# A change to a kernel

A Trainium2 kernel in raw Bass. Each change is traced through the code before it is run; then its result is given, and at the end why.

## The inputs

From the reference program:

~~~python
kernel_name = 'mk_xattn_ffn_d1_seqx_r8_b8fdf1'
~~~

The reference program's inputs, by name, type and shape:

~~~text
x: float32 [64, 64, 128]
ctx_1024: float32 [64, 64, 128]
L0_xattn_Wq: float32 [128, 128]
L0_xattn_bq: float32 [128]
L0_xattn_Wkv: float32 [256, 128]
L0_xattn_bkv: float32 [256]
L0_xattn_q_gamma: float32 [8]
L0_xattn_k_gamma: float32 [8]
L0_ffn_w1: float32 [128, 512]
L0_ffn_b1: float32 [512]
L0_ffn_w2: float32 [512, 128]
L0_ffn_b2: float32 [128]
~~~

## The kernel

This version passes the check below. Parts that the changes do not touch are left out, as marked.

~~~python
from contextlib import ExitStack
import numpy as np
import concourse.bass as bass
from concourse import mybir
F32 = mybir.dt.float32
F16 = mybir.dt.float16
I32 = mybir.dt.int32
ALU = mybir.AluOpType
ACT = mybir.ActivationFunctionType
AX = mybir.AxisListType
P = 128
BATCH, SEQ, DIM = 64, 64, 128
TOKENS = BATCH * SEQ
HEADS, DH = 16, 8
FF = 512
TILES = TOKENS // P
STEPS = TILES // 2
PAIRS = HEADS // 2
ROWS = 32
KT = HEADS * ROWS // P
SIDE = 2 * HEADS * ROWS
K_BASE = SIDE + ROWS
VW = 16
VB = 5
GT = 4
GROUPS = TILES // GT
GTOK = GT * P
CH = FF // P
UNITS = 2
# ... lines 30 to 32 left out
RC = 4 * HEADS + 4
LN_EPS = 1e-5
# ... lines 35 to 38 left out
def xattn_ffn(nc, x_d, ctx_d, wq_d, bq_d, wkv_d, bkv_d, gq_d, gk_d, w1_d, b1_d, w2_d, b2_d, out_d):
    x_tok = x_d.rearrange("b n d -> (b n) d").rearrange("(t p) d -> p t d", p=P)
    c_tok = ctx_d.rearrange("b n d -> (b n) d").rearrange("(t p) d -> p t d", p=P)
# ... lines 42 to 47 stand in the diff
        return not isinstance(n, int) or 0 <= n < count
    ctx = ExitStack()
    with ctx:
        def sb(name, shape, dt=F32):
            return ctx.enter_context(nc.sbuf_tensor(name, shape, dt))
        def ps(name, shape, dt=F32):
            return ctx.enter_context(nc.psum_tensor(name, shape, dt))
        ident = sb("ident", [P, P])
        ident16 = sb("ident16", [P, P], F16)
        pick16 = sb("pick16", [P, P], F16)
        minus_half = sb("minus_half", [P, 4])
        rms_eps = sb("rms_eps", [P, 1])
# ... lines 60 to 64 left out
        wq_c = sb("wq_c", [P, DIM])
        wkv_raw = sb("wkv_raw", [P, 2, DIM])
        wqT = sb("wqT", [P, DIM])
        wqgT = sb("wqgT", [P, DIM])
# ... lines 69 to 74 stand in the diff
        gqk = sb("gqk", [P, DH])
        w1 = sb("w1", [P, FF])
        w1_last = sb("w1_last", [P, FF])
        w2 = sb("w2", [P, CH, DIM])
        B_K, B_2, B_END = 0, DIM, 2 * DIM
        BR = 96
        b_rows = sb("b_rows", [BR, B_END])
        b_rest = sb("b_rest", [BR, B_END])
        b_parts = sb("b_parts", [P, B_END], F16)
        one_row = sb("one_row", [1, P])
        x_all = sb("x_all", [P, TOKENS])
        c_in = [sb(f"c_in{k}", [P, 2, DIM]) for k in range(2)]
        stats = [sb(f"stats{k}", [P, 4, 3]) for k in range(2)]
        stats_guard = sb("stats_guard", [P, 6])
        moments = sb("moments", [P, 1, 2])
        var_eps = sb("var_eps", [P, 4])
        rstd = [sb(f"rstd{k}", [P, 4]) for k in range(2)]
        xn2_all = sb("xn2_all", [P, TOKENS])
        xn = sb("xn", [P, 2, DIM])
        xcT = sb("xcT", [P, 2, 2, P])
        qk_sq = sb("qk_sq", [P, 2, 2, DIM])
        ms = sb("ms", [P, RC])
        ms_ln = sb("ms_ln", [P, RC])
        rms_inv = sb("rms_inv", [P, RC])
        qk_hat = sb("qk_hat", [P, 2, 2, DIM])
        parts = [sb(f"parts{k}", [P, 2 * K_BASE + 32], F16) for k in range(2)]
        def side(buf, which):
            return parts[buf][:, K_BASE * which:K_BASE * which + SIDE]
        def slot(buf, which, n):
            return side(buf, which).rearrange("p (g s d) -> p g s d", s=4, d=DH)[:, :, n, :]
# ... lines 105 to 109 left out
        partsT = [sb(f"partsT{buf}", [P, 2, 2, KT, P], F16) for buf in range(2)]
# ... lines 111 to 114 left out
        den_inv = sb("den_inv", [P, 2 * HEADS])
# ... lines 116 to 118 left out
        minus_max = sb("minus_max", [P, TILES * HEADS], F16)
        row_max = sb("row_max", [P, 4, KT])
# ... lines 121 to 126 stand in the diff
        frac = [sb(f"frac{u}", [P, UW], I32) for u in range(UNITS)]
        g_lo = [sb(f"g_lo{k}", [P, UW]) for k in range(3)]
        y_raw = [sb(f"y_raw{u}", [P, UW]) for u in range(UNITS)]
        act_q = [sb(f"act_q{u}", [P, UW // GTOK, GTOK]) for u in range(UNITS)]
        banks_p = ps("banks_p", [P, 2048])
        bank_in = banks_p[:, 0:512]
        bank_x = banks_p[:, 512:1024]
        bank_qk = banks_p[:, 1024:1536]
        bank_o = banks_p[:, 1536:2048]
        g_hi = banks_p[:, 512:1536]
        qg_k = banks_p[:, 768:1792].rearrange("p (w r) -> p w r", w=2)[:, :, 0:2 * DIM]
        bank_turn = bank_o.bitcast(F16)
# ... lines 139 to 152 stand in the diff
            actq0_used ff_proj ffr_ready y_ready y_stored tail_sum tail_act tail_proj tail_rounded tail_ready""".split()
        S = {n: ctx.enter_context(nc.semaphore(n)) for n in names}
        def wait(eng, name, value):
            if not isinstance(value, int) or value > 0:
                eng.wait_ge(S[name], value)
        def wait_alone(eng, name, value):
            wait(eng, name, value)
            if not isinstance(value, int):
# ... lines 161 to 166 stand in the diff
            with eng.If(bits > SAFE_BITS):
                if before is not None:
# ... lines 169 to 171 left out
                eng.wait_ge(S["g_done"], TILES + 1)
        def tok(step_or_group, tile, tiles_per):
            return bass.ds((step_or_group * tiles_per + tile) * P, P)
        @block.sync
        def _(sp):
            def load_x(s):
                wait(sp, "x_loaded", s * 16)
                sp.dma_start(x_all[:, bass.ds(s * 2 * P, 2 * P)].rearrange("p (t d) -> p t d", t=2),
                             x_tok[:, bass.ds(s * 2, 2), :]).then_inc(S["x_loaded"], 16)
            def load_c(s, par):
                wait(sp, "c_loaded", s * 16)
# ... lines 183 to 191 stand in the diff
            sp.dma_start(b_rows[:, B_2:B_END], b2_d.unsqueeze(0).to_broadcast([BR, DIM])).then_inc(S["b2_loaded"], 16)
            load_x(2)
            load_x(3)
            def guard(t):
                sp.wait_ge(S["g_done"], t + 1)
                sp.dma_start(x_guard[:], x_tok[:, t, :]).then_inc(S["g_loaded"], 16)
                sp.dma_start(c_guard[:], c_tok[:, t, :]).then_inc(S["g_loaded"], 16)
            def turn_parts(s):
                sp.wait_ge(S["hi_ready"], s + 1)
                sp.wait_ge(S["shift_ready"], s + 1)
                sp.wait_ge(S["lo_ready"], s + 1)
                wait(sp, "scores_ready", 4 * (s - 1))
# ... lines 204 to 211 stand in the diff
                if runs(s + 4, STEPS):
                    load_x(s + 4)
                if s == 3:
                    sp.dma_start(w1[:], w1_d).then_inc(S["ffw_loaded"], 16)
                if s == 4:
                    sp.dma_start(w1_last[:], w1_d[DIM - 1:DIM, :].to_broadcast([P, FF])).then_inc(S["ffw_loaded"], 16)
# ... lines 218 to 234 left out
        def _(pool):
# ... lines 236 to 238 left out
            g.affine_select(out=ident[:], in_=ident[:], compare_op=ALU.not_equal, fill=1.0, base=0,
                            pattern=[[-1, P]], channel_multiplier=1).then_inc(S["identity_ready"], 1)
            g.memset(minus_half[:], -0.5).then_inc(S["consts_set"], 1)
            pool.wait_ge(S["consts_set"], 1)
            for k in range(2):
                g.memset(v_blk[k][:], 0.0).then_inc(S["v_cleared"], 1)
            pool.wait_ge(S["v_cleared"], 2)
            pool.wait_ge(S["v_template"], 3)
# ... lines 247 to 254 stand in the diff
                st, rs = stats[i % 2], rstd[i % 2]
                if first:
# ... lines 257 to 285 stand in the diff
                wait(pool, f"parts_t{s % 2}", 32 * (s // 2))
                g.tensor_copy(slot(s % 2, 0, 3)[:, :, 0].rearrange("p (t k i) -> p t k i", t=2, i=4),
                              minus_max[:, s * 2 * HEADS:(s + 1) * 2 * HEADS].rearrange("p (t i k) -> p t k i", t=2, i=4)).then_inc(S["shift_ready"], 1)
            def lows(s):
                wait(pool, "hi_ready", s + 1)
                wait(pool, f"parts_t{s % 2}", 32 * (s // 2))
                g.tensor_tensor(low_slot[s % 2], qk_hat[:].rearrange("p w t (h d) -> p w (t h) d", d=DH), high_slots[s % 2][:, :, :, 0, :],
                                ALU.subtract).then_inc(S["lo_ready"], 1)
            def residual(s):
                wait(pool, "attn_ready", s + 1)
                xs = x_all[:, bass.ds(s * 2 * P, 2 * P)]
                g.tensor_tensor(xs, xs, attn[:], ALU.add).then_inc(S["x1_ready"], 1)
# ... lines 298 to 303 stand in the diff
                if runs(i - 3, STEPS) and i >= STEPS - 2:
                    residual(i - 3)
# ... lines 306 to 325 stand in the diff
                wait(pool, "slope_done", n + 1)
                if gr + 1 < GROUPS:
# ... lines 328 to 330 left out
                g.tensor_tensor(y_raw[u][:], g_lo[n % 3][:], y_raw[u][:], ALU.add).then_inc(S[f"gelu{u}_done"], 1)
            step(STEPS + 1)
            for gr in range(GROUPS - 1):
                f_interpolate(gr, 0)
                if gr == 0:
                    step(STEPS + 2)
                f_interpolate(gr, 1)
            f_interpolate(GROUPS - 1, 0)
        @block.scalar
        def _(act):
# ... lines 341 to 347 stand in the diff
                    act.wait_ge(S["v_template"], 3)
                a.activation(v_blk[k][:].rearrange("p b q h e -> p (b q) (h e)"),
                             v_blank[:].unsqueeze(1).to_broadcast([P, 4 * PAIRS, 2 * VW]), ACT.Copy).then_inc(S["v_blanked"], 1)
            def copy_in(s):
                wait(act, "in_t", s + 1)
                wait(act, "v_proj", s)
                a.activation(xcT[:].rearrange("p a t n -> p (a t n)"), bank_in, ACT.Copy).then_inc(S["in_t_copied"], 1)
            def square(s):
                wait(act, "qk_proj", s + 1)
                wait(act, "ms_ready", s)
                a.activation(qk_sq[:].rearrange("p w t d -> p (w t d)"), bank_qk, ACT.Square).then_inc(S["qk_squared"], 1)
            def rms(s):
                wait(act, "ms_ready", s + 1)
                cols = 4 * HEADS
                if with_rms(s - 2):
                    cols = RC if s >= 5 else RC - 2
                    wait(act, "ln_var", s + 2)
                a.activation(ms_ln[:, 0:cols], ms[:, 0:cols], ACT.Ln, bias=rms_eps[:], scale=1.0 / DH).then_inc(S["ms_logged"], 1)
# ... lines 366 to 372 stand in the diff
                wait(act, "pv_done", s + 1)
                wait(act, "out_back", s)
                a.activation(outT[:].rearrange("p t g n -> p (t g n)"), bank_o, ACT.Copy).then_inc(S["outT_copied"], 1)
# ... lines 376 to 379 left out
            def step(i):
                if runs(i - 1, STEPS):
                    exps(i - 1, 0)
                    exps(i - 1, 1)
                if runs(i + 2, STEPS):
                    copy_in(i + 2)
                if runs(i - 1, STEPS):
                    exps(i - 1, 2)
                if runs(i - 2, STEPS):
                    copy_outT(i - 2)
                if runs(i - 1, STEPS):
                    exps(i - 1, 3)
                if runs(i + 2, STEPS):
# ... lines 393 to 417 stand in the diff
                wait(act, "x2_t", gr + 1)
                wait(act, "h_proj", UNITS * (gr - 1))
                a.activation(x2T[gr % 2][:], bank_in, ACT.Copy, scale=FIX).then_inc(S["x2_t_copied"], 1)
# ... lines 421 to 440 left out
            def unit(stage, n):
                if n < UNITS * GROUPS:
                    stage(n // UNITS, n % UNITS)
# ... lines 444 to 480 left out
        def _(dve):
# ... lines 482 to 499 left out
            for buf in range(2):
                v.memset(slot(buf, 1, 3)[:, :, 0], 1.0).then_inc(S["parts_zeroed"], 1)
            dve.wait_ge(S["pick_set"], 1)
            for part in range(3):
                v.memset(pick16[32 * part:32 * part + 1, :], 1.0).then_inc(S["consts_ready"], 1)
            v.memset(minus_max[:], 0.0).then_inc(S["g_done"], 1)
            def by_token(s):
# ... lines 507 to 518 stand in the diff
                v.tensor_reduce(ms[:, 0:4 * HEADS], qk_sq[:].rearrange("p w t (h d) -> p (w t h) d", d=DH), AX.X, ALU.add).then_inc(S["ms_ready"], 1)
            def normalise(s):
                wait(dve, "rms_ready", s + 1)
# ... lines 522 to 527 left out
            def highs(s):
                wait(dve, "qk_normed", s + 1)
                wait(dve, f"parts_t{s % 2}", 32 * (s // 2))
                hat = qk_hat[:].rearrange("p w t (h d) -> p w (t h) d", d=DH)
                v.tensor_copy(high_slots[s % 2], hat.unsqueeze(3).to_broadcast([P, 2, 2 * HEADS, 2, DH])).then_inc(S["hi_ready"], 1)
            def bias_v(s):
# ... lines 534 to 539 left out
                for half in range(2):
                    rows = slice(64 * half, 64 * half + 64)
# ... lines 542 to 545 left out
            def heads_out(s):
# ... lines 547 to 551 left out
                v.tensor_tensor(attn[:].rearrange("p (c d) -> p c d", d=DH), o[:, :, 0:DH],
                                den_inv[:].unsqueeze(2).to_broadcast([P, 2 * HEADS, DH]), ALU.mult).then_inc(S["attn_ready"], 1)
            def step(i):
                if runs(i + 1, STEPS):
                    normalise(i + 1)
                    highs(i + 1)
                if runs(i - 3, STEPS):
# ... lines 559 to 578 stand in the diff
            for gg in range(2):
                v.tensor_copy(wqT[:].rearrange("p (g f i d) -> p g i f d", g=2, f=2, d=DH)[:, gg],
                              bank_x[:, 64 * gg:64 * gg + 64].rearrange("p (i f d) -> p i f d", f=2, d=DH)).then_inc(S["wq_ready"], 1)
            done = 8
            def setup(instruction, then=True):
                nonlocal done
# ... lines 585 to 605 left out
            v.tensor_reduce(bound_sq[:], gqk_sq[:], AX.X, ALU.max).then_inc(S["bound_sq_ready"], 1)
# ... lines 607 to 613 left out
            for half in range(2):
                rows = slice(64 * half, 64 * half + 64)
                for gg in range(2):
                    setup(v.tensor_copy(bv_rep[rows, :, gg, :], kv[rows, 8 * gg + half:8 * gg + 8:2, :, 1]), then=False)
            dve.wait_ge(S["bk_ready"], 2)
            dve.wait_ge(S["setup_dve"], done)
            def guard(t):
                dve.wait_ge(S["g_loaded"], 2 * 16 * t + 32)
# ... lines 622 to 638 stand in the diff
                                    banks_s[j][:].rearrange("p (i k n) -> p i k n", i=2, n=64)[:, :, 0:KT, :],
                                    AX.X, ALU.max).then_inc(S["g_max"], 1)
                dve.wait_ge(S["g_max"], 2 * t + 2)
                v.tensor_scalar(minus_max[:, bass.ds(t * HEADS, HEADS)], row_max[:].rearrange("p i k -> p (i k)"),
                                -1.0, LOWEST_SHIFT, ALU.mult, ALU.max).then_inc(S["g_done"], 1)
# ... lines 644 to 651 left out
            for stage in range(2, 5):
                bias_parts(slice(0, B_END), stage, "b_ready")
            for i in range(1, STEPS - 2):
                step(i)
                if i == 7:
                    dve.wait_ge(S["ffw_loaded"], 16 * 3)
                    v.tensor_tensor(w1[:], w1[:], w1_last[:], ALU.subtract).then_inc(S["ffn_ready"], 1)
# ... lines 659 to 664 stand in the diff
            def f_segment(gr, u):
                n = UNITS * gr + u
# ... lines 667 to 690 left out
            def f_out(gr):
                wait(dve, "ffr_ready", gr + 1)
                xs = x_all[:, gr * GTOK:(gr + 1) * GTOK]
                v.scalar_tensor_tensor(xs, bank_o, ROUND / FIX, xs, ALU.subtract, ALU.add).then_inc(S["y_ready"], 1)
            def group(gr):
                f_rise(gr, 0)
                f_slope(gr, 0)
                if gr >= 1:
# ... lines 699 to 704 stand in the diff
                if gr == 0:
                    heads_out(STEPS - 1)
# ... lines 707 to 713 left out
                    ln2_statistics(STEPS - 1)
            round_first(0)
# ... lines 716 to 730 stand in the diff
            lo = g_lo[(UNITS * GROUPS - 1) % 3]
            dve.wait_ge(S["slope_done"], UNITS * GROUPS)
            dve.wait_ge(S["ff_proj"], last)
            for c in range(2):
                cols = slice(GTOK * c, GTOK * c + GTOK)
                v.tensor_tensor(y_raw[1][:, cols], lo[:, cols], y_raw[1][:, cols], ALU.add).then_inc(S["tail_sum"], 1)
# ... lines 737 to 741 left out
            for half in range(2):
                dve.wait_ge(S["tail_rounded"], half + 1)
                xs = x_all[:, last * GTOK + 2 * DIM * half:last * GTOK + 2 * DIM * half + 2 * DIM]
                v.scalar_tensor_tensor(xs, banks_s[0][:, GTOK * half:GTOK * half + 2 * DIM], ROUND / FIX, xs,
                                       ALU.subtract, ALU.add).then_inc(S["tail_ready"], 1)
        @block.tensor
        def _(pe):
            t_ = nc.tensor
            pe.wait_ge(S["identity_ready"], 1)
# ... lines 751 to 765 stand in the diff
            def transpose_in(s):
                wait(pe, "c_loaded", (s + 1) * 16)
                wait(pe, "in_t_copied", s)
# ... lines 769 to 799 stand in the diff
                    for half in range(2):
                        w = wvT[:, half, :, :, :].rearrange("p i g d -> p (i g d)")
                        last = t_.matmul(bank_x[64 * half:64 * half + 64, 64 * b:64 * b + 64],
                                         xcT[:, 1, b // 2, 64 * (b % 2):64 * (b % 2) + 64], w, start=True, stop=True)
                last.then_inc(S["v_proj"], 1)
            def scores(s, t):
                wait(pe, f"parts_t{s % 2}", 32 * (s // 2 + 1))
                for i in range(4):
                    if t == 0:
                        wait(pe, "probs_ready", 4 * s + i - 3)
                    rg = slice(ROWS * i, ROWS * i + ROWS)
                    for k in range(KT):
                        half, gg = k % 2, k // 2
                        for b in range(2):
                            cols, c0 = slice(64 * b, 64 * b + 64), (2 * t + gg) * P + 64 * b
                            last = t_.matmul(bank_s(i)[64 * half:64 * half + 64, c0:c0 + 64],
# ... lines 816 to 819 left out
            def times_v(s, t):
# ... lines 821 to 824 left out
                for gg in range(2):
                    for b in range(2):
                        for i in range(4):
                            c0 = (2 * t + gg) * P + 64 * b
                            last = t_.matmul(bank_o[ROWS * i:ROWS * i + ROWS, c0:c0 + 64],
# ... lines 830 to 834 left out
            def out_back(s):
                wait(pe, "outT_copied", s + 1)
                for a in range(4):
                    last = t_.transpose(bank_o[:, P * a:P * a + P], outT[:, a // 2, a % 2, :], ident[:])
                last.then_inc(S["out_back"], 1)
            def step(i):
                for t in range(2):
                    if runs(i - 1, STEPS):
                        scores(i - 1, t)
                if runs(i + 2, STEPS):
                    transpose_in(i + 2)
                for t in range(2):
                    if runs(i - 2, STEPS):
                        times_v(i - 2, t)
                if runs(i + 2, STEPS):
# ... lines 850 to 876 stand in the diff
                    rg = slice(ROWS * i, ROWS * i + ROWS)
# ... lines 878 to 887 stand in the diff
                wait(pe, "xn2_ready", 4 * (gr + 1))
                if gr == 0:
                    pe.wait_ge(S["in_t_copied"], STEPS)
                wait(pe, "x2_t_copied", gr)
                for t in range(GT):
                    last = t_.transpose(bank_in[:, P * t:P * t + P], xn2_all[:, (GT * gr + t) * P:(GT * gr + t + 1) * P], ident[:])
                last.then_inc(S["x2_t"], 1)
            def hidden(gr, u):
# ... lines 896 to 898 left out
                for c in range(CH // UNITS):
                    f0 = P * (CH // UNITS * u + c)
                    last = t_.matmul(banks_s[u][:, GTOK * c:GTOK * (c + 1)], w1[:, f0:f0 + P], x2T[gr % 2][:], start=True, stop=True)
                last.then_inc(S["h_proj"], 1)
            def down(gr, u):
# ... lines 904 to 910 left out
                for t in range(GT):
                    out = bank_o[:, DIM * t:DIM * t + DIM]
                    for c in range(CH // UNITS):
                        last = t_.matmul(out, act_q[u][:, c, P * t:P * t + P], w2[:, CH // UNITS * u + c, :],
# ... lines 915 to 1002 left out
~~~

## The check

Each version is built for the chip and then run in the instruction-level simulator with its race detector on. The run must end, and the outputs must be finite and agree with the reference within bounds. A version can fail by a data race, a semaphore race, a deadlock, NaN or inf, wrong values, a read of memory that it has not written, or a refusal by the build. The simulator fills memory that was never written with NaN and refuses most reads of bytes that still belong to an earlier tile. The race detector takes semaphore waits and drains, with what follows from them, as order. Queue order serves between TensorE's matmuls and transposes, except in the row-tile case below; on another engine it does not order a compute instruction's write after an earlier compute instruction's read, whatever the distance. It also counts as data races, when nothing orders them, two engines on one PSUM bank and 32-partition quadrant, reads included; two matmuls from different row tiles of one tiling mode into one bank and quadrant; and two Pool instructions in which different Q7 cores both read or both write the same 16 partitions, the cores being counted from each operand's start partition. A wait on an engine's compute instruction covers its earlier compute instructions. Most reads of SBUF or PSUM bytes last written under another tensor's name are refused, padding included.

## Change 1, to the kernel above

~~~diff
--- before.py
+++ after.py
@@ -42,6 +42,8 @@
     out_tok = out_d.rearrange("b n d -> (b n) d").rearrange("(t p) d -> p t d", p=P)
     wkv_v = wkv_d.rearrange("(c p) i -> p c i", p=P)
     w2_v = w2_d.rearrange("(c p) d -> p c d", p=P)
+    def powers(i):
+        return i + 4 if i < 1 else i + 4 - (STEPS - 3)
     def with_rms(i):
         return 1 <= i <= STEPS - 3
     def runs(n, count):
@@ -69,6 +71,8 @@
         wkT = sb("wkT", [P, HEADS, DH])
         wvT = sb("wvT", [P, 2, 4, 2, DH])
         bkv_rep = sb("bkv_rep", [P, 2 * DIM])
+        bkv_row = sb("bkv_row", [1, 2 * DIM])
+        bk_row = sb("bk_row", [1, DIM])
         bv_rep = sb("bv_rep", [P, 4, 2, DH])
         gq_rep = sb("gq_rep", [P, DH])
         gk_rep = sb("gk_rep", [P, DH])
@@ -121,6 +125,16 @@
         x_guard = sb("x_guard", [P, DIM])
         c_guard = sb("c_guard", [P, DIM])
         xn_guard = sb("xn_guard", [P, 1, DIM])
+        g_var_eps = sb("g_var_eps", [P, 1])
+        g_rstd = sb("g_rstd", [P, 1])
+        g_xcT = sb("g_xcT", [P, 2, P])
+        g_sq = sb("g_sq", [P, 2, DIM])
+        g_ms = sb("g_ms", [P, 2 * HEADS])
+        g_ms_ln = sb("g_ms_ln", [P, 2 * HEADS])
+        g_rms_inv = sb("g_rms_inv", [P, 2 * HEADS])
+        g_hat = sb("g_hat", [P, 2, DIM])
+        g_parts = sb("g_parts", [P, 2, SIDE // 2], F16)
+        g_partsT = sb("g_partsT", [P, 2, KT, P], F16)
         x2T = [sb(f"x2T{k}", [P, GTOK]) for k in range(2)]
         hz = [sb(f"hz{u}", [P, UW]) for u in range(UNITS)]
         seg0 = [sb(f"seg0{u}", [P, UW]) for u in range(UNITS)]
@@ -139,14 +153,17 @@
         banks_s = [ps(f"banks_s{t}", [P, 1024]) for t in range(2)]
         def bank_s(i):
             return banks_s[i // 2][:, 512 * (i % 2):512 * (i % 2 + 1)]
-        names = """wq_loaded wkv_loaded bq_loaded gammas_loaded bkv_loaded b2_loaded ffw_loaded b1_loaded identity_set identity_ready consts_set consts_ready
-            pick_set one_set b_zeroed v_template v_cleared v_ones v_blanked parts_zeroed parts_cleared wq_centred wq_transposed wkv_transposed wq_ready wqg_ready w_ready setup_dve
-            gqk_ready bk_ready b_ready ffn_ready
-            x_loaded c_loaded c_free ln_stats ln_var ln_rstd xn_ready
+        g_in = bank_s(0)[:, 256:512]
+        g_q = bank_s(1)[:, 256:384]
+        g_qk = bank_s(2)[:, 256:512]
+        names = """wq_loaded wkv_loaded bq_loaded gammas_loaded bkv_row_loaded bkv_loaded b2_loaded ffw_loaded b1_loaded identity_set identity_ready consts_set consts_ready
+            pick_set one_set b_zeroed v_template v_cleared v_ones v_blanked parts_zeroed g_cleared wq_centred wq_transposed wkv_transposed wq_ready wqg_ready w_ready w_ready_act setup_dve
+            gqk_ready bk_row_ready bk_ready b_ready ffn_ready
+            x_loaded c_loaded c_free ln_stats ln_var ln_rstd xn_centred xn_first xn_ready
             in_t in_t_copied qk_proj qk_squared ms_ready ms_logged rms_ready qk_normed
             hi_ready shift_ready lo_ready parts_t0 parts_t1 scores_ready probs_ready v_proj v_evac
             pv_done outT_copied out_back den_ready attn_ready x1_ready
-            bound_sq_ready g_done g_loaded g_stats g_moments g_var g_rstd g_xn g_in_t g_in_copied
+            bound_sq_ready g_done g_loaded g_stats g_moments g_var g_rstd g_centred g_xn g_in_t g_in_copied
             g_qk g_squared g_ms g_logged g_rms g_normed  g_high g_parts_t g_parts_copied g_scores g_max
             ln2_stats xn2_ready x2_t x2_t_copied hz_first h_proj hz_ready
             seg_ready frac_ready glo_ready ghi_ready rise_ready slope_done gelu0_done gelu1_done actq0_ready actq1_ready
@@ -161,6 +178,8 @@
                 eng.nop(nofuse=True)
         block = ctx.enter_context(nc.Block())
         SAFE_BITS = int(np.float32((SAFE_SCORE / DH) ** 2).view(np.int32))
+        def kvT(gg):
+            return (bank_qk, bank_o)[gg][:, 0:DIM].rearrange("p (h d e) -> p h d e", d=DH, e=2)
         def guarded(eng, tile_stages, before=None):
             eng.wait_ge(S["bound_sq_ready"], 1)
             bits = eng.value_load(bound_sq[0:1, 0:1].bitcast(I32))
@@ -183,9 +202,9 @@
                 wait(sp, "c_free", s * 16 if not isinstance(s, int) or s > 1 else 0)
                 sp.dma_start(c_in[par][:], c_tok[:, bass.ds(s * 2, 2), :]).then_inc(S["c_loaded"], 16)
             load_x(0)
+            sp.dma_start(wq_c[:, DIM - 1:DIM], bq_d.unsqueeze(1)).then_inc(S["bq_loaded"], 16)
             load_c(0, 0)
-            for dst, src in ((gq_rep[:], gq_d), (gk_rep[:], gk_d)):
-                sp.dma_start(dst, src.unsqueeze(0).to_broadcast([P, DH])).then_inc(S["gammas_loaded"], 16)
+            sp.dma_start(bkv_row[:], bkv_d.unsqueeze(0)).then_inc(S["bkv_row_loaded"], 16)
             sp.dma_start(bkv_rep[:], bkv_d.unsqueeze(0).to_broadcast([P, 2 * DIM])).then_inc(S["bkv_loaded"], 16)
             load_x(1)
             load_c(1, 1)
@@ -204,8 +223,8 @@
                 for which in range(2):
                     sp.dma_start_transpose(partsT[s % 2][:, which, :, :, :].rearrange("p t k n -> p (t k) n"),
                                            side(s % 2, which)).then_inc(S[f"parts_t{s % 2}"], 16)
+            load_c(2, 0)
             guarded(sp, guard)
-            load_c(2, 0)
             for s in range(STEPS):
                 if runs(s + 3, STEPS):
                     load_c(s + 3, (s + 1) % 2)
@@ -247,8 +266,16 @@
             for k in range(2):
                 g.tensor_copy(v_blk[k][:].rearrange("p b q h e -> p (b q) h e")[:, :, :, DH],
                               v_blank[:].rearrange("p (h e) -> p h e", e=VW)[:, :, DH].unsqueeze(1).to_broadcast([P, 4 * PAIRS, 2])).then_inc(S["v_ones"], 1)
-            def unit(out, x, mean, by, done):
-                g.tensor_scalar(out[:, 0:DIM - 1], x[:, 0:DIM - 1], mean, by, ALU.subtract, ALU.mult).then_inc(S[done], 1)
+            def centre(out, x, mean, n, done):
+                return g.tensor_tensor(out[:, :, 0:DIM - 1], x.rearrange("p (t d) -> p t d", t=n)[:, :, 0:DIM - 1],
+                                       mean.to_broadcast([P, n, DIM - 1]), ALU.subtract).then_inc(S[done], 1)
+            def scale(out, by, n, done):
+                return g.tensor_tensor(out[:, :, 0:DIM - 1], out[:, :, 0:DIM - 1],
+                                       by.unsqueeze(2).to_broadcast([P, n, DIM - 1]), ALU.mult).then_inc(S[done], 1)
+            def centre_x(s):
+                wait(pool, "ln_stats", s + 1)
+                wait(pool, "in_t", s)
+                centre(xn[:], x_all[:, s * 2 * P:(s + 1) * 2 * P], stats[(s - 3) % 2][:, 0:2, 1:2], 2, "xn_centred")
             def norms(i):
                 first, second = runs(i + 3, STEPS), runs(i - 3, STEPS)
                 cols = slice(0 if first else 2, 4 if second else 2)
@@ -257,29 +284,23 @@
                     wait(pool, "ln_stats", i + 4)
                 if second:
                     wait(pool, "ln2_stats", i - 2)
-                wait(pool, "xn_ready", 2 * min(i + 2, STEPS))
+                wait(pool, "xn_ready", min(i + 2, STEPS - 1))
                 wait(pool, "xn2_ready", 2 * (i - 4))
                 if with_rms(i):
                     rs = rms_inv[:, 4 * HEADS:RC]
                     wait(pool, "ms_logged", i + 2)
                     g.tensor_scalar(ms[:, 4 * HEADS + cols.start:4 * HEADS + cols.stop], st[:, cols, 2], DH / DIM, DH * (LN_EPS - RMS_EPS),
                                     ALU.mult, ALU.add).then_inc(S["ln_var"], 1)
-                    if first:
-                        wait(pool, "in_t", i + 3)
                     pool.wait_ge(S["rms_ready"], i + 3)
                 else:
                     g.tensor_scalar(var_eps[:, cols], st[:, cols, 2], 1.0 / DIM, LN_EPS, ALU.mult, ALU.add).then_inc(S["ln_var"], 1)
                     pool.wait_ge(S["ln_var"], i + 4)
                     g.tensor_tensor(rs[:, cols], var_eps[:, cols], minus_half[:, cols], ALU.pow).then_inc(S["ln_rstd"], 1)
-                    if first:
-                        wait(pool, "in_t", i + 3)
-                    pool.wait_ge(S["ln_rstd"], i + 4 if i < 1 else i + 4 - (STEPS - 3))
-                for t in range(2):
-                    if first:
-                        unit(xn[:, t, :], x_all[:, tok(i + 3, t, 2)], st[:, t, 1:2], rs[:, t:t + 1], "xn_ready")
-                for t in range(2):
-                    if second:
-                        unit(xn2_all[:, tok(i - 3, t, 2)], x_all[:, tok(i - 3, t, 2)], st[:, 2 + t, 1:2], rs[:, 2 + t:3 + t], "xn2_ready")
+                    if first and i > -3:
+                        pool.wait_ge(S["ln_rstd"], powers(i))
+                if first and i > -3:
+                    pool.wait_ge(S["xn_centred"], i + 3)
+                    scale(xn[:], rs[:, 0:2], 2, "xn_ready")
             def shift(s):
                 if s == 0:
                     pool.wait_ge(S["parts_zeroed"], 6)
@@ -298,6 +319,8 @@
             def step(i):
                 if runs(i - 3, STEPS) and i < STEPS - 2:
                     residual(i - 3)
+                if runs(i + 3, STEPS) and i > -3:
+                    centre_x(i + 3)
                 if runs(i + 1, STEPS):
                     shift(i + 1)
                     lows(i + 1)
@@ -306,20 +329,20 @@
                 norms(i)
             step(-3)
             g.tensor_copy(ident16[:], ident[:]).then_inc(S["consts_ready"], 1)
+            step(-2)
             def clear_parts():
-                pool.wait_ge(S["parts_zeroed"], 6)
-                g.memset(parts[0][:], 0.0).then_inc(S["parts_cleared"], 1)
-                pool.wait_ge(S["parts_cleared"], 1)
-                g.memset(slot(0, 1, 3)[:, :, 0], 1.0).then_inc(S["parts_cleared"], 1)
+                g.memset(g_parts[:], 0.0).then_inc(S["g_cleared"], 1)
             def guard(t):
                 wait_alone(pool, "g_moments", t + 1)
-                g.tensor_scalar(var_eps[:, 0:1], moments[:, :, 1], 1.0, LN_EPS, ALU.mult, ALU.add).then_inc(S["g_var"], 1)
+                g.tensor_scalar(g_var_eps[:], moments[:, :, 1], 1.0, LN_EPS, ALU.mult, ALU.add).then_inc(S["g_var"], 1)
+                centre(xn_guard[:], x_guard[:], moments[:, :, 0:1], 1, "g_centred")
                 pool.wait_ge(S["g_var"], t + 1)
-                g.tensor_tensor(rstd[0][:, 0:1], var_eps[:, 0:1], minus_half[:, 0:1], ALU.pow).then_inc(S["g_rstd"], 1)
-                wait_alone(pool, "g_rstd", t + 1)
-                unit(xn_guard[:, 0, :], x_guard[:], moments[:, 0, 0:1], rstd[0][:, 0:1], "g_xn")
+                g.tensor_tensor(g_rstd[:], g_var_eps[:], minus_half[:, 0:1], ALU.pow).then_inc(S["g_rstd"], 1)
+                pool.wait_ge(S["g_centred"], t + 1)
+                pool.wait_ge(S["g_rstd"], t + 1)
+                scale(xn_guard[:], g_rstd[:], 1, "g_xn")
             guarded(pool, guard, clear_parts)
-            for i in range(-2, STEPS + 1):
+            for i in range(-1, STEPS + 1):
                 step(i)
             def f_interpolate(gr, u):
                 n = UNITS * gr + u
@@ -341,7 +364,8 @@
             a = nc.scalar
             act.dma_start(wkv_raw[:], wkv_v).then_inc(S["wkv_loaded"], 16)
             act.dma_start(wq_raw[:], wq_d).then_inc(S["wq_loaded"], 16)
-            act.dma_start(wq_c[:, DIM - 1:DIM], bq_d.unsqueeze(1)).then_inc(S["bq_loaded"], 16)
+            for dst, src in ((gq_rep[:], gq_d), (gk_rep[:], gk_d)):
+                act.dma_start(dst, src.unsqueeze(0).to_broadcast([P, DH])).then_inc(S["gammas_loaded"], 16)
             a.preload_act_table_set("natural_log_exp_and_others")
             def blank_v(k):
                 if k == 2:
@@ -366,7 +390,7 @@
                 wait(act, "ms_logged", s + 1)
                 wait(act, "qk_normed", s)
                 if with_rms(s - 2):
-                    wait(act, "xn_ready", 2 * min(s + 1, STEPS))
+                    wait(act, "xn_ready", min(s, STEPS - 1))
                     wait(act, "xn2_ready", 2 * (s - 5))
                 a.activation(rms_inv[:, 0:cols], ms_ln[:, 0:cols], ACT.Exp, scale=-0.5).then_inc(S["rms_ready"], 1)
             def copy_outT(s):
@@ -393,25 +417,35 @@
                     square(i + 2)
                 if runs(i + 2, STEPS):
                     rms(i + 2)
-            act.wait_ge(S["setup_dve"], 5)
-            for k in range(2, 4):
-                blank_v(k)
+            blank_v(2)
+            act.wait_ge(S["wkv_transposed"], 1)
+            for half in range(2):
+                a.activation(wkT[:, 8 + 4 * half:12 + 4 * half, :], kvT(1)[:, half::2, :, 0], ACT.Copy).then_inc(S["w_ready_act"], 1)
+                a.activation(wvT[:, half, :, 1, :], kvT(1)[:, half::2, :, 1], ACT.Copy).then_inc(S["w_ready_act"], 1)
             def guard(t):
                 act.wait_ge(S["g_in_t"], t + 1)
-                a.activation(xcT[:, :, 0, :], bank_in[:, 0:2 * P].rearrange("p (a n) -> p a n", a=2), ACT.Copy).then_inc(S["g_in_copied"], 1)
+                a.activation(g_xcT[:].rearrange("p a n -> p (a n)"), g_in, ACT.Copy).then_inc(S["g_in_copied"], 1)
                 act.wait_ge(S["g_qk"], t + 1)
-                a.activation(qk_sq[:, 0, :, :], bank_qk.rearrange("p (w r) -> p w r", w=2)[:, :, 0:DIM], ACT.Square).then_inc(S["g_squared"], 1)
+                a.activation(g_sq[:, 0, :], g_q, ACT.Square).then_inc(S["g_squared"], 1)
+                a.activation(g_sq[:, 1, :], g_qk[:, DIM:2 * DIM], ACT.Square).then_inc(S["g_squared"], 1)
                 act.wait_ge(S["g_ms"], t + 1)
-                a.activation(ms_ln[:, 0:2 * HEADS], ms[:, 0:2 * HEADS], ACT.Ln, bias=rms_eps[:], scale=1.0 / DH).then_inc(S["g_logged"], 1)
+                a.activation(g_ms_ln[:], g_ms[:], ACT.Ln, bias=rms_eps[:], scale=1.0 / DH).then_inc(S["g_logged"], 1)
                 act.wait_ge(S["g_logged"], t + 1)
-                a.activation(rms_inv[:, 0:2 * HEADS], ms_ln[:, 0:2 * HEADS], ACT.Exp, scale=-0.5).then_inc(S["g_rms"], 1)
+                a.activation(g_rms_inv[:], g_ms_ln[:], ACT.Exp, scale=-0.5).then_inc(S["g_rms"], 1)
                 act.wait_ge(S["g_parts_t"], t + 1)
-                a.activation(partsT[0][:, :, 0, :, :].rearrange("p w k n -> p w (k n)"), bank_turn.rearrange("p (w r) -> p w r", w=2), ACT.Copy).then_inc(S["g_parts_copied"], 1)
+                a.activation(g_partsT[:].rearrange("p w k n -> p w (k n)"), bank_turn.rearrange("p (w r) -> p w r", w=2), ACT.Copy).then_inc(S["g_parts_copied"], 1)
+            act.wait_ge(S["setup_dve"], 5)
+            copy_in(0)
             guarded(act, guard)
-            copy_in(0)
-            blank_v(4)
             square(0)
             rms(0)
+            blank_v(3)
+            copy_in(1)
+            blank_v(4)
+            square(1)
+            rms(1)
+            for i in range(0, STEPS - 2):
+                step(i)
             for i in range(-1, STEPS - 2):
                 step(i)
             def copy_x2(gr):
@@ -507,12 +541,23 @@
                 return x_all[:, bass.ds(s * 2 * P, 2 * P)].rearrange("p (t d) -> p d t", t=2)
             def ln_statistics(s):
                 wait(dve, "x_loaded", (s + 1) * 16)
-                wait(dve, "xn_ready", 2 * (s - 1))
+                wait(dve, "xn_ready", s - 2)
                 v.bn_stats(stats[(s - 3) % 2][:, 0:2, :].rearrange("p t e -> p (t e)"), by_token(s)).then_inc(S["ln_stats"], 1)
             def ln2_statistics(s):
                 wait(dve, "x1_ready", s + 1)
                 wait(dve, "xn2_ready", 2 * (s - 1))
                 v.bn_stats(stats[(s + 3) % 2][:, 2:4, :].rearrange("p t e -> p (t e)"), by_token(s)).then_inc(S["ln2_stats"], 1)
+            def norm_x2(s):
+                if with_rms(s + 3):
+                    wait(dve, "rms_ready", s + 6)
+                    rs = rms_inv[:, 4 * HEADS:RC]
+                else:
+                    wait(dve, "ln_rstd", powers(s + 3))
+                    rs = rstd[(s + 3) % 2]
+                st = stats[(s + 3) % 2]
+                for t in range(2):
+                    v.tensor_scalar(xn2_all[:, tok(s, t, 2)][:, 0:DIM - 1], x_all[:, tok(s, t, 2)][:, 0:DIM - 1], st[:, 2 + t, 1:2], rs[:, 2 + t:3 + t],
+                                    ALU.subtract, ALU.mult).then_inc(S["xn2_ready"], 1)
             def mean_square(s):
                 wait(dve, "qk_squared", s + 1)
                 wait(dve, "ms_logged", s)
@@ -559,20 +604,29 @@
                     ln2_statistics(i - 3)
                 if runs(i + 4, STEPS):
                     ln_statistics(i + 4)
+                if runs(i - 4, STEPS):
+                    norm_x2(i - 4)
                 if runs(i + 2, STEPS):
                     mean_square(i + 2)
                     bias_v(i + 2)
                 if runs(i - 2, STEPS) and i < STEPS - 3:
                     heads_out(i - 2)
+            ln_statistics(0)
             dve.wait_ge(S["wq_loaded"], 16)
             v.tensor_scalar(wq_c[:, 0:DIM - 1], wq_raw[:, 0:DIM - 1], wq_raw[:, DIM - 1:DIM], None, ALU.subtract).then_inc(S["wq_centred"], 1)
-            ln_statistics(0)
+            dve.wait_ge(S["bkv_row_loaded"], 16)
+            row = bkv_row[:].rearrange("p (h d e) -> p h d e", d=DH, e=2)
+            for gg in range(2):
+                v.tensor_copy(bk_row[:, 64 * gg:64 * gg + 64].rearrange("p (f i d) -> p f i d", f=2, d=DH),
+                              row[:, 8 * gg:8 * gg + 8, :, 0].rearrange("p (i f) d -> p f i d", f=2)).then_inc(S["bk_row_ready"], 1)
             dve.wait_ge(S["wkv_transposed"], 1)
-            for gg in range(2):
-                kvT = bank_qk[:, DIM + DIM * gg:2 * DIM + DIM * gg].rearrange("p (h d e) -> p h d e", d=DH, e=2)
-                for half in range(2):
-                    v.tensor_copy(wkT[:, 8 * gg + 4 * half:8 * gg + 4 * half + 4, :], kvT[:, half::2, :, 0]).then_inc(S["w_ready"], 1)
-                    v.tensor_copy(wvT[:, half, :, gg, :], kvT[:, half::2, :, 1]).then_inc(S["w_ready"], 1)
+            for half in range(2):
+                v.tensor_copy(wkT[:, 4 * half:4 * half + 4, :], kvT(0)[:, half::2, :, 0]).then_inc(S["w_ready"], 1)
+                v.tensor_copy(wvT[:, half, :, 0, :], kvT(0)[:, half::2, :, 1]).then_inc(S["w_ready"], 1)
+            dve.wait_ge(S["ln_rstd"], 1)
+            for t in range(2):
+                v.tensor_scalar(xn[:, t, 0:DIM - 1], x_all[:, P * t:P * t + DIM - 1], stats[1][:, t, 1:2], rstd[1][:, t:t + 1],
+                                ALU.subtract, ALU.mult).then_inc(S["xn_first"], 1)
             dve.wait_ge(S["gammas_loaded"], 32)
             v.scalar_tensor_tensor(gqk[:], gq_rep[:], float(DH) ** -0.5, gk_rep[:], ALU.mult, ALU.mult).then_inc(S["gqk_ready"], 1)
             dve.wait_ge(S["wq_transposed"], 1)
@@ -622,17 +676,16 @@
                 v.bn_stats(stats_guard[:], x_guard[:]).then_inc(S["g_stats"], 1)
                 wait_alone(dve, "g_stats", t + 1)
                 v.bn_aggr(moments[:, 0, :], stats_guard[:]).then_inc(S["g_moments"], 1)
-                dve.wait_ge(S["g_squared"], t + 1)
-                v.tensor_reduce(ms[:, 0:2 * HEADS], qk_sq[:, 0, :, :].rearrange("p q (h d) -> p (q h) d", d=DH), AX.X, ALU.add).then_inc(S["g_ms"], 1)
+                dve.wait_ge(S["g_squared"], 2 * t + 2)
+                v.tensor_reduce(g_ms[:], g_sq[:].rearrange("p q (h d) -> p (q h) d", d=DH), AX.X, ALU.add).then_inc(S["g_ms"], 1)
                 dve.wait_ge(S["g_rms"], t + 1)
-                hat = qk_hat[:, 0, :, :].rearrange("p t (h d) -> p (t h) d", d=DH)
-                v.tensor_tensor(qk_hat[:, 0, :, :].rearrange("p t (h d) -> p t h d", d=DH),
-                                qg_k[:, :, 0:DIM].rearrange("p w (e d) -> p w e d", d=DH),
-                                rms_inv[:, 0:2 * HEADS].rearrange("p (w e) -> p w e", w=2).unsqueeze(3).to_broadcast([P, 2, HEADS, DH]), ALU.mult).then_inc(S["g_normed"], 1)
+                v.tensor_tensor(g_hat[:].rearrange("p t (h d) -> p (t h) d", d=DH), g_qk.rearrange("p (e d) -> p e d", d=DH),
+                                g_rms_inv[:].unsqueeze(2).to_broadcast([P, 2 * HEADS, DH]), ALU.mult).then_inc(S["g_normed"], 1)
                 dve.wait_ge(S["g_normed"], t + 1)
-                dve.wait_ge(S["parts_cleared"], 2)
+                dve.wait_ge(S["g_cleared"], 1)
                 for which in range(2):
-                    v.tensor_copy(slot(0, which, 1)[:, 0:HEADS, :], hat[:, HEADS * which:HEADS * which + HEADS, :]).then_inc(S["g_high"], 1)
+                    v.tensor_copy(g_parts[:, which, :].rearrange("p (g s d) -> p g s d", s=4, d=DH)[:, :, 1, :],
+                                  g_hat[:, which, :].rearrange("p (h d) -> p h d", d=DH)).then_inc(S["g_high"], 1)
                 dve.wait_ge(S["g_scores"], t + 1)
                 for j in range(2):
                     v.tensor_reduce(row_max[:, 2 * j:2 * j + 2, :],
@@ -659,6 +712,7 @@
             normalise(STEPS - 1)
             highs(STEPS - 1)
             heads_out(STEPS - 5)
+            norm_x2(STEPS - 6)
             def round_first(u):
                 dve.wait_ge(S["h_proj"], u + 1)
                 v.tensor_scalar(hz[u][:], g_hi, ROUND, None, ALU.add).then_inc(S["hz_first"], 1)
@@ -699,6 +753,8 @@
                     f_round(gr - 1, 1)
                 if gr + 1 < GROUPS:
                     f_segment(gr + 1, 0)
+                    if 1 <= gr <= 2:
+                        norm_x2(STEPS - 3 + gr)
                     f_fraction(gr + 1, 0)
                 f_rise(gr, 1)
                 f_slope(gr, 1)
@@ -716,15 +772,18 @@
             ln2_statistics(STEPS - 5)
             f_segment(0, 0)
             f_fraction(0, 0)
+            norm_x2(STEPS - 5)
             heads_out(STEPS - 4)
             ln2_statistics(STEPS - 4)
             round_first(1)
             f_segment(0, 1)
             f_fraction(0, 1)
+            norm_x2(STEPS - 4)
             heads_out(STEPS - 3)
             ln2_statistics(STEPS - 3)
             heads_out(STEPS - 2)
             ln2_statistics(STEPS - 2)
+            norm_x2(STEPS - 3)
             for gr in range(GROUPS):
                 group(gr)
             last = GROUPS - 1
@@ -751,15 +810,14 @@
             def warm(times):
                 for _ in range(times):
                     t_.matmul(banks_s[1][:, 0:512], ident[:], ident[:].unsqueeze(1).to_broadcast([P, 4, P]), start=True, stop=True)
-            warm(1)
+            warm(2)
             pe.wait_ge(S["wkv_loaded"], 16)
             for c in range(2):
-                last = t_.transpose(bank_qk[:, DIM * (c + 1):DIM * (c + 2)], wkv_raw[:, c, :], ident[:])
+                last = t_.transpose((bank_qk, bank_o)[c][:, 0:DIM], wkv_raw[:, c, :], ident[:])
             last.then_inc(S["wkv_transposed"], 1)
             pe.wait_ge(S["wq_centred"], 1)
             pe.wait_ge(S["bq_loaded"], 16)
             t_.transpose(bank_x[:, 0:DIM], wq_c[:], ident[:]).then_inc(S["wq_transposed"], 1)
-            warm(1)
             def bias(bank, b0, width, times):
                 t_.matmul(bank.rearrange("p (t d) -> p t d", t=times), pick16[:],
                           b_parts[:, b0:b0 + width].unsqueeze(1).to_broadcast([P, times, width]), start=True, stop=False)
@@ -769,31 +827,41 @@
                 for t in range(2):
                     last = t_.transpose(bank_in[:, P * (2 + t):P * (3 + t)], c_in[s % 2][:, t, :], ident[:])
                 last.then_inc(S["c_free"], 32 if s == 0 else 16)
-                wait(pe, "xn_ready", 2 * (s + 1))
+                if s == 0:
+                    pe.wait_ge(S["xn_first"], 2)
+                else:
+                    wait(pe, "xn_ready", s)
                 for t in range(2):
                     last = t_.transpose(bank_in[:, P * t:P * t + P], xn[:, t, :], ident[:])
                 last.then_inc(S["in_t"], 1)
+            def early_bias():
+                pe.wait_ge(S["one_set"], 1)
+                pe.wait_ge(S["bk_row_ready"], 2)
+                t_.matmul(bank_qk[:, 2 * DIM:4 * DIM].rearrange("p (t d) -> p t d", t=2), one_row[:],
+                          bk_row[:].unsqueeze(1).to_broadcast([1, 2, DIM]), start=True, stop=False)
             def project(s):
                 wait(pe, "qk_normed", s)
                 wait(pe, "v_evac", 2 * s)
+                if s == 0:
+                    pe.wait_ge(S["w_ready"], 4)
+                    pe.wait_ge(S["w_ready_act"], 4)
+                if s == 3:
+                    pe.wait_ge(S["b_ready"], 1)
+                if s < 3:
+                    early_bias()
+                else:
+                    bias(bank_qk[:, 2 * DIM:4 * DIM], B_K, DIM, 2)
                 wait(pe, "in_t_copied", s + 1)
                 for t in range(2):
-                    t_.matmul(bank_qk[:, DIM * t:DIM * (t + 1)], xcT[:, 0, t, :], wqT[:], start=True, stop=True)
-                early = s < 3
-                if s == 3:
-                    pe.wait_ge(S["b_ready"], 1)
-                if not early:
-                    bias(bank_qk[:, 2 * DIM:4 * DIM], B_K, DIM, 2)
+                    t_.matmul(bank_qk[:, DIM * (2 + t):DIM * (3 + t)], xcT[:, 1, t, :], wkT[:].rearrange("p h d -> p (h d)"),
+                              start=False, stop=(t == 1))
+                if s == 0:
+                    pe.wait_ge(S["wq_ready"], 2)
                 for t in range(2):
-                    last = t_.matmul(bank_qk[:, DIM * (2 + t):DIM * (3 + t)], xcT[:, 1, t, :], wkT[:].rearrange("p h d -> p (h d)"),
-                                     start=(early and t == 0), stop=(not early and t == 1))
-                if early:
-                    if s == 0:
-                        pe.wait_ge(S["one_set"], 1)
-                        pe.wait_ge(S["bk_ready"], 2)
-                    last = t_.matmul(bank_qk[:, 2 * DIM:4 * DIM].rearrange("p (t d) -> p t d", t=2), one_row[:],
-                                     b_rows[0:1, B_K:B_K + DIM].unsqueeze(1).to_broadcast([1, 2, DIM]), start=False, stop=True)
+                    last = t_.matmul(bank_qk[:, DIM * t:DIM * (t + 1)], xcT[:, 0, t, :], wqT[:], start=True, stop=True)
                 last.then_inc(S["qk_proj"], 1)
+                if s == 0:
+                    pe.wait_ge(S["wqg_ready"], 1)
                 for t in range(2):
                     t_.matmul(bank_x[:, DIM * (2 + t):DIM * (3 + t)], xcT[:, 0, t, :], wqgT[:], start=True, stop=True)
                 for b in range(4):
@@ -850,27 +918,20 @@
                     project(i + 2)
                 if runs(i - 2, STEPS):
                     out_back(i - 2)
-            pe.wait_ge(S["wq_ready"], 2)
-            pe.wait_ge(S["wqg_ready"], 1)
-            pe.wait_ge(S["w_ready"], 8)
-            pe.wait_ge(S["consts_ready"], 4)
             def guard(t):
                 pe.wait_ge(S["g_xn"], t + 1)
-                t_.transpose(bank_in[:, 0:P], xn_guard[:, 0, :], ident[:])
-                t_.transpose(bank_in[:, P:2 * P], c_guard[:], ident[:]).then_inc(S["g_in_t"], 1)
-                pe.wait_ge(S["one_set"], 1)
-                pe.wait_ge(S["bk_ready"], 2)
+                t_.transpose(g_in[:, 0:P], xn_guard[:, 0, :], ident[:])
+                t_.transpose(g_in[:, P:2 * P], c_guard[:], ident[:]).then_inc(S["g_in_t"], 1)
                 pe.wait_ge(S["g_in_copied"], t + 1)
-                t_.matmul(bank_qk[:, 0:DIM], xcT[:, 0, 0, :], wqT[:], start=True, stop=True)
-                t_.matmul(bank_qk[:, 2 * DIM:3 * DIM], xcT[:, 1, 0, :], wkT[:].rearrange("p h d -> p (h d)"), start=True, stop=False)
-                t_.matmul(bank_qk[:, 2 * DIM:3 * DIM], one_row[:], b_rows[0:1, B_K:B_K + DIM], start=False, stop=True)
-                t_.matmul(bank_x[:, 2 * DIM:3 * DIM], xcT[:, 0, 0, :], wqgT[:], start=True, stop=True).then_inc(S["g_qk"], 1)
+                t_.matmul(g_q, g_xcT[:, 0, :], wqT[:], start=True, stop=True)
+                t_.matmul(g_qk[:, 0:DIM], g_xcT[:, 0, :], wqgT[:], start=True, stop=True)
+                t_.matmul(g_qk[:, DIM:2 * DIM], one_row[:], bk_row[:], start=True, stop=False)
+                t_.matmul(g_qk[:, DIM:2 * DIM], g_xcT[:, 1, :], wkT[:].rearrange("p h d -> p (h d)"), start=False, stop=True).then_inc(S["g_qk"], 1)
                 pe.wait_ge(S["g_high"], 2 * t + 2)
                 for which in range(2):
-                    rows = side(0, which)
                     for k in range(KT):
                         c0 = (which * KT + k) * P
-                        last = t_.transpose(bank_turn[:, c0:c0 + P], rows[:, P * k:P * k + P], ident16[:])
+                        last = t_.transpose(bank_turn[:, c0:c0 + P], g_parts[:, which, P * k:P * k + P], ident16[:])
                 last.then_inc(S["g_parts_t"], 1)
                 pe.wait_ge(S["g_parts_copied"], t + 1)
                 for i in range(4):
@@ -878,10 +939,17 @@
                     for k in range(KT):
                         for b in range(2):
                             cols = slice(64 * b, 64 * b + 64)
-                            last = t_.matmul(bank_s(i)[cols, 64 * k:64 * k + 64], partsT[0][rg, 0, 0, k, cols], partsT[0][rg, 1, 0, k, cols],
+                            last = t_.matmul(bank_s(i)[cols, 64 * k:64 * k + 64], g_partsT[rg, 0, k, cols], g_partsT[rg, 1, k, cols],
                                              start=True, stop=True, tile_position=(ROWS * i, 64 * b))
                 last.then_inc(S["g_scores"], 1)
+            transpose_in(0)
+            project(0)
+            transpose_in(1)
+            pe.wait_ge(S["consts_ready"], 4)
             guarded(pe, guard)
+            project(1)
+            for i in range(0, STEPS - 2):
+                step(i)
             for i in range(-2, STEPS - 2):
                 step(i)
             def transpose_x2(gr):
~~~

### Trace

1. Hunks in order.
- `powers(i)`: names the `ln_rstd` count.
- New SBUF: `bkv_row`, `bk_row`, and private guard buffers `g_*`.
- PSUM views: `g_in` in bank_s(0), `g_q` in bank_s(1), `g_qk` in bank_s(2). New semaphores: `xn_centred`, `xn_first`, `bk_row_ready`, `w_ready_act`, `g_cleared`, `g_centred`.
- `kvT(gg)`: bank_qk or bank_o, first 256 bytes-of-element columns `h d e`.
- SP: loads reordered, `load_c(2, 0)` before the guard.
- Pool: `centre`/`scale` in place of `unit`; `xn_ready` now counts once per step from s=1; step(-2) before the guard.
- ACT: gamma loads, half of the kv weight copies, guard on private buffers, copy_in/square/rms for 0 and 1 written out, a loop `range(0, STEPS - 2)` added above the old one.
- DVE: first xn, `norm_x2`, bk_row, kv copies.
- PE: kv transposes into two banks, `early_bias`, project reordered, transpose_in/project for 0 and 1 written out, a loop `range(0, STEPS - 2)` added above the old one.

2. `kvT(gg)` takes `[:, 0:DIM]` with h·d·e = 8·8·2 = 128 columns. PE writes `(bank_qk, bank_o)[c][:, 0:DIM]`, the same columns. DVE reads bank_qk and ACT reads bank_o, both after `wkv_transposed` 1. The banks differ, so there is no collision between the two readers. `w_ready` counts 4 and `w_ready_act` counts 4, as `project(0)` waits. This closes.

3. xn for s=0. Pool step(-3) does var_eps and rstd[1] (-3 % 2 = 1), raising `ln_rstd` to 1. DVE waits `ln_rstd` 1, reads stats[1] and rstd[1], and raises `xn_first` to 2. `transpose_in(0)` waits for 2. Then Pool's `centre_x(1)` overwrites xn after `in_t` 1. Closed by `wait(pool, "in_t", s)`.

4. xn for s=1. Pool i=-2 waits `ln_stats` 2 and raises `xn_centred` to 1. `powers(-2)` = 2, `xn_centred` >= i+3 = 1, and `scale` raises `xn_ready` to 1. `transpose_in(1)` waits for 1. The counts agree. Where DVE issues `ln_statistics(1)` stands in left-out lines, so its place against the DVE guard cannot be checked. At i=12, `centre_x(15)` and `xn_ready` 15 match `transpose_in(15)`'s wait for 15.

5. `norm_x2`. For s=0, `with_rms(3)` holds and it waits `rms_ready` 6. For s=10 (STEPS-6), with_rms(13) holds and the wait is for 16. For s=11, powers(14) = 14+4-13 = 5. Power increments come at i = -3, -2, -1, 0 (four), then 14, 15, 16. The fifth is i=14, so the count holds.

6. `early_bias`: a one-partition K=1 matmul with start=True over columns 256:512 of bank_qk, then the wkT matmuls with start=False. The q matmuls with start=True follow. They clear the bits of the bank, but the k sums are complete by then and data is kept (the Trainium skill's PSUM page: only bits are cleared, not data). Values survive.

7. The ACT main sequence. Which steps run? Before: copy_in(0), square(0), rms(0), then step(-1)..step(13). After: 0 and 1 written out, then `for i in range(0, STEPS - 2): step(i)`, i = 0..13, and the next line, an unchanged context line, is `for i in range(-1, STEPS - 2): step(i)`. Nothing removes that old loop. Pool's own loop was replaced (`-for i in range(-2, ...)`, `+for i in range(-1, ...)`), whereas ACT's was kept. So ACT runs the 14 steps, then 15 more.

8. The same on PE. After `project(1)` and steps 0..13, the retained `for i in range(-2, STEPS - 2)` runs step(-2), which again does `transpose_in(0)` and `project(0)`, up to step(13) again. `runs` is a pure range test, so it does not block repeats. Do the waits block them? They are >= waits on counters that already passed these values, so they pass at once.

9. PE at the seam by numbers. In step(13) PE does scores(12), `transpose_in(15)`, times_v(11), `project(15)` (waits `qk_normed` 15, `v_evac` 30, `in_t_copied` 16) and out_back(11) (waits `outT_copied` 12). Step(-2) then gives `transpose_in(0)`: `c_loaded` 16, `in_t_copied` 0, `xn_first` 2, all met. `project(0)`: `qk_normed` 0 and `v_evac` 0 are no waits; `w_ready` 4, `w_ready_act` 4, `one_set`, `bk_row_ready` 2 are met. `early_bias` writes bank_qk 256:512, which is banks_p columns 1280:1536.

10. Who reads those columns? DVE `normalise(15)` reads `qg_k`: columns 768:1024 and 1280:1536, after `rms_ready` 16. ACT `square(15)` reads the whole of bank_qk after `qk_proj` 16. Does PE wait on either? A correct wait would be `qk_normed` 16, and the latest value PE waited for is 15. `outT_copied` 12 comes from ACT's copy_outT(11), issued before `square(15)`. Nothing orders PE's write after those reads: same bank, same quadrants, same bytes.

11. ACT at the seam. Step(-1) does `copy_in(1)`: `in_t` 2 and `v_proj` 1 are already met, so it rewrites xcT. `project(15)`'s v matmuls read xcT after `qk_proj` 16, and ACT has waited only for `qk_proj` 16, not `v_proj` 16. It also reads bank_in while PE's repeated transposes may write it. A second unordered pair.

12. Does a hang come first? At the seam neither PE nor ACT is blocked, since old thresholds are lower than the counters. The first pass feeds Pool and DVE the counts they expect, and extra increments only release waits sooner. Wrong values would follow too (xcT and bank_qk overwritten under step 15), but later than the races.

13. Forecast: the retained loops repeat the attention steps on PE and ACT, and the first fault met is PE's repeated `project(0)` on bank_qk, or ACT's repeated `copy_in(1)` on xcT, unordered with the accesses of step 15. These races hold on every schedule. A hang through the left-out place of `ln_statistics(1)` is only possible. The check should report a data race.

Verdict before the run: it fails with a data race (chance of passing: 3 in 100).

### Result

The version failed with a data race.

~~~text
PsumBankConflict: PSUM bank conflict (core 0): PE WRITE(banks_p) and the earlier Activation READ(banks_p) both use PSUM bank 2, partitions 0-31, and nothing orders them: the earlier instruction is Activation instruction #137 and engine PE is only synchronized with Activation instructions through #135.
Prior Instruction I-1109 : ACT Activation wait:S[ms_ready]>=15 out=[dt.float32@qk_sq_set:[[512, 128], [1, 512]]] in=[dt.float32@banks_p_set+1024:[[2048, 128], [1, 512]], 0, 1, 0] func=ActivationFunctionType.Square  update:S[qk_squared]++1
Current Instruction I-4471 :  PE Matmult wait:S[bk_row_ready]>=2 out=[dt.float32@banks_p_set+1280:[[2048, 128], [1, 256]]] in=[dt.float32@bk_row_set:[[128, 1], [0, 2], [1, 128]], dt.float32@one_row_set:[[128, 1], [1, 128]]] start_tensor_calc=True stop_tensor_calc=False tile_size=(32, 128) tile_position=(0, 0) 
~~~

## Trying a fix

Steps 7 to 10 found it. I-1109, Activation #137, is `square(15)`: `ms_ready` 15, columns from 1024. I-4471 is the repeated `early_bias` at 1280; PE is ordered only through #135. The second loops on PE and ACT must both go, since their first steps are already written out.

~~~diff
--- before.py
+++ after.py
@@ -446,6 +446,4 @@
             rms(1)
             for i in range(0, STEPS - 2):
-                step(i)
-            for i in range(-1, STEPS - 2):
                 step(i)
             def copy_x2(gr):
@@ -951,6 +949,4 @@
             for i in range(0, STEPS - 2):
                 step(i)
-            for i in range(-2, STEPS - 2):
-                step(i)
             def transpose_x2(gr):
                 wait(pe, "xn2_ready", 4 * (gr + 1))
~~~

With the old loops gone, PE and ACT each run every attention step once: 0 and 1 written out, 2 to 15 through steps 0 to 13. No count of `in_t`, `qk_proj` or `rms_ready` passes 16. The failing run got through step 15 before any report, which speaks for the new waits. The later `norm_x2` calls find their `ln_rstd` counts up to 9. A fault in the feed-forward tail, not reached before, is the remaining risk. Chance of passing: 88 in 100.

The patched version passed the check.

The pass confirms that one run of each loop suffices; the patched version was not run on a chip. The patch cures the repeat and gives up nothing of the change. Two forecast phrases are too wide. "every attention step once": steps 0 to 13 carry `scores` and `exps` only to 12, and the calls after those are not in the printed lines. "got through step 15": the message shows ACT no further than `square(15)`, with the rest of that step unseen.

## Why change 1 failed

Two engines on one PSUM bank and quadrant need an order, reads included: the check says so, and so does the PSUM page of the Trainium skill. Before the change each `project(s)` ran once, and from s = 1 its wait for `qk_normed` s put it behind the earlier reads of `bank_qk`. A chip is exposed too: nothing holds the write back from a bank still being read, which that page says can raise `PSUM_COLLISION` and give wrong data.

The trace in hindsight. The forecast of the trace was right; steps 7 to 10 decided it.

Step 1 is false in "first 256 bytes-of-element columns": `[:, 0:DIM]` is 128 fp32 columns, 512 bytes, as step 2 counts. Its list of new semaphores leaves out `bkv_row_loaded`.

Step 5's list of power increments stops too early: `step(STEPS + 1)` and `step(STEPS + 2)` add i = 17 and 18, but the fifth is still i = 14.

Step 11's second fault, the repeated `copy_in(1)` on `xcT`, goes with the same loops, so the patched version does not have it. Step 4 left the place of `ln_statistics(1)` open in left-out lines; the pass shows no hang there in the checked run.

To carry over. When loop trips are written out ahead of a loop or its range is changed, list every engine's full sequence of step indices and check that each runs once, since `>=` waits on counters already passed do not stop a repeat.
